# A change to a kernel

A Trainium2 kernel in raw Bass. Each change is traced through the code before it is run; then its result is given, and at the end why.

## The inputs

From the reference program:

~~~python
kernel_name = 'mk_decoder_postln_d2_seqx_r4_c6d460'
~~~

The reference program's inputs, by name, type and shape:

~~~text
x: float32 [4, 512, 512]
ctx_1024: float32 [4, 512, 256]
L0_attn_q_w: float32 [512, 512]
L0_attn_q_b: float32 [512]
L0_attn_k_w: float32 [512, 512]
L0_attn_k_b: float32 [512]
L0_attn_v_w: float32 [512, 512]
L0_attn_v_b: float32 [512]
L0_attn_o_w: float32 [512, 512]
L0_attn_o_b: float32 [512]
L0_xattn_in_proj_w: float32 [512, 256]
L0_xattn_conv_w: float32 [512, 1, 4]
L0_xattn_conv_b: float32 [512]
L0_xattn_x_proj_w: float32 [48, 512]
L0_xattn_dt_proj_w: float32 [512, 16]
L0_xattn_dt_proj_b: float32 [512]
L0_xattn_A_log: float32 [512, 16]
L0_xattn_D: float32 [512]
L0_ffn_w_fc: float32 [1280, 512]
L0_ffn_w_proj: float32 [512, 1280]
L1_attn_weight_qkv: float32 [768, 512]
L1_attn_weight_proj: float32 [512, 512]
L1_xattn_Wq: float32 [512, 2048]
L1_xattn_Wk: float32 [256, 2048]
L1_xattn_Wv: float32 [256, 2048]
L1_xattn_Wo: float32 [2048, 512]
L1_xattn_gq: float32 [128]
L1_xattn_gk: float32 [128]
L1_ffn_lut: float32 [16]
L1_ffn_gate_idx: int32 [1376, 512]
L1_ffn_up_idx: int32 [1376, 512]
L1_ffn_down_idx: int32 [512, 1376]
~~~

## The kernel

This version passes the check below. Parts that the changes do not touch are left out, as marked.

~~~python
from contextlib import ExitStack
import numpy as np
import concourse.bass as bass
from concourse import mybir
F32 = mybir.dt.float32
F32R = mybir.dt.float32r
I32 = mybir.dt.int32
U32 = mybir.dt.uint32
ALU = mybir.AluOpType
ACT = mybir.ActivationFunctionType
AX = mybir.AxisListType
P = 128
B, S, D = 4, 512, 512
KD = D // P
NT = S // P
CTX = 256
KC = CTX // P
# ... lines 18 to 26 left out
XH, XD = 16, 128
XI = XH * XD
# ... lines 29 to 40 left out
START = 1
STORED0 = 16
def after(c, per, k):
    return c * per + k
# ... lines 45 to 49 left out
    def __call__(self, name, shape, dt=F32):
        t = self.nc.alloc_sbuf_tensor_at(name, shape, dt, offset=self.at)
        size = 4
        for n in shape[1:]:
            size *= n
        self.at += (size + 31) // 32 * 32
        return t
def build(nc, io, stages=5):
# ... lines 58 to 63 stand in the diff
        def sem(name):
            sems.append(ctx.enter_context(nc.semaphore(name)))
            return sems[-1]
        bank = [ctx.enter_context(nc.psum_tensor(f"bank{i}", [P, 512], F32)) for i in range(8)]
        sb = Space(nc, 16512)
        ident = sb("ident", [P, P])
        ones = sb("ones", [P, P])
# ... lines 71 to 95 left out
        a_done = sem("a_done")
# ... lines 97 to 99 left out
        TILES4 = {}
        def list4(*names):
            for name in names:
                TILES4[name] = len(TILES4)
        list4(*[("k", 0, t) for t in range(NT)], *[("v", 0, t) for t in range(NT)], *[("x", k) for k in range(KD)],
              ("q", 0), ("kT", 0))
        for hh in range(XH):
# ... lines 107 to 133 left out
        PER_A = [28, 4 + KF0, 16, len(TILES4), 4 + KF1]
        RING = [2, 4, 4, 3, 4]
        PER_V = [16, 4, 4, 4 * XH + 4, KF1 + 4]
        PER_T = [8, 4, 4, 4, 4]
        A0, V0, T0 = ([sum(per[:n]) * B for n in range(6)] for per in (PER_A, PER_V, PER_T))
# ... lines 139 to 143 left out
        def ln_first(dve, T, k, free, psum, x, scalar=None):
# ... lines 145 to 147 left out
            else:
                dve.scalar_tensor_tensor(rsum[:, k, :], psum, scalar, x, ALU.mult, ALU.add)\
# ... lines 150 to 161 left out
        def ln_last(dve, T, k, dst):
            dve.wait_ge(ln_rstd, START + T + 1)
            dve.tensor_scalar(dst, rsum[:, k, :], mv[:, k, 0:1], rstd[:, k, 0:1],
                              ALU.subtract, ALU.mult).then_inc(ln_out, 1)
# ... lines 166 to 168 left out
        w_in = s1("w_in", [P, KC, DI])
# ... lines 170 to 175 left out
        A = s1("A", [P, KI, NST])
        ctxT = s1("ctxT", [P, KC, S])
# ... lines 178 to 246 left out
        s4 = Space(nc, shared_end)
        oT = s4("oT", [P, XH, S]); woh = s4("woh", [P, 2, D])
        oT_end = s4.at
        s5w = Space(nc, oT_end)
        v4 = s4("v4", [P, 2, NT, 4 * XD])
        kt4 = s4("kt4", [P, NT, 4 * XD])
        w_hi3 = Space(nc, s4.at)("w_hi3", [P, 2, D], F32R); q4 = s4("q4", [P, 2, S])
        sq = s4("sq", [P, S])
        w_lo3 = Space(nc, s4.at)("w_lo3", [P, 2, D], F32R); kr = s4("kr", [P, 2, S])
        rq = s4("rq", [P, 2, 2, 4]); kss = s4("kss", [P, NT, 4])
        o_hi3 = Space(nc, s4.at)("o_hi3", [P, 2, S], F32R); o_lo3 = Space(nc, s4.at + 2 * 4 * S)("o_lo3", [P, 2, S], F32R)
        p4 = s4("p4", [P, NT, S]); pT = s4("pT", [P, NT, S])
        sm4 = s4("sm4", [P, 16])
        lx = s4("lx", [P, LUT // 2], U32); le = s4("le", [P, LUT // 2], U32)
        idx = s4("idx", [P, UL], I32); msk = s4("msk", [P, 4, UL], I32); val = s4("val", [P, 8, UL])
        early_at = s4.at
# ... lines 263 to 271 stand in the diff
        ctx_rounded = sem("ctx_rounded"); ctx_split = sem("ctx_split"); x3_split = sem("x3_split")
        o_rounded = sem("o_rounded"); o_split = sem("o_split")
        GROUPS = XH // 4
        ctx4_loaded = sem("ctx4_loaded"); g2_ready = sem("g2_ready")
        wo_loaded = [sem("wo_loaded0"), sem("wo_loaded1")]; wo_used = sem("wo_used")
        rq_full = sem("rq_full"); rq_raw = sem("rq_raw"); rq_one = sem("rq_one"); rq_pow = sem("rq_pow")
        k_square = sem("k_square"); k_sum = sem("k_sum"); k_mean = sem("k_mean"); k_pow = sem("k_pow"); k_scaled = sem("k_scaled")
        max_ready = sem("max_ready"); nmax_ready = sem("nmax_ready"); p_exp = sem("p_exp")
        rs_ready = sem("rs_ready"); p_ready = sem("p_ready")
# ... lines 281 to 295 left out
        if max(s1.at, s5w.at, s4.at) > SBUF_END or s3.at > s3w_at or s3w.at > early_at or s5.at > oT_end:
            raise ValueError(f"too much: {s1.at} {s2.at} {s3.at} {s3w.at} {s4.at} {s5.at} {s5w.at}")
# ... lines 298 to 309 left out
        def _(sp):
# ... lines 311 to 350 left out
            if stages >= 2:
                sp.wait_ge(a_full, START + A0[0] + after(B - 1, PER_A[0], 24))
# ... lines 353 to 361 left out
            if stages >= 4:
# ... lines 363 to 366 left out
                def load_wxk(n):
                    g = n % GROUPS
                    sp.wait_ge(wxk_split, START + n)
                    sp.dma_start(wxk[:, :, :], io["Wk"].rearrange("(k p) n -> p k n", p=P)[:, :, g * 512:(g + 1) * 512])\
                        .then_inc(wxk_loaded, 16)
                def load_wxv(n):
                    g = n % GROUPS
                    sp.wait_ge(wxv_split, START + n)
                    sp.dma_start(wxv[:, :, :], io["Wv"].rearrange("(k p) n -> p k n", p=P)[:, :, g * 512:(g + 1) * 512])\
                        .then_inc(wxv_loaded, 16)
                def load_wxq(n):
                    hh = n % XH
                    if n >= 2:
# ... lines 380 to 385 stand in the diff
                load_wxq(0)
                load_wxq(1)
                for n, name in enumerate(("gq", "gk")):
                    sp.dma_start(g2[:, n:n + 1], io[name]).then_inc(stage_loaded[3], 16)
                sp.dma_start(lut[:, :], io["lut"].partition_broadcast(P)).then_inc(lut_in, 16)
                def store_unit(c, hh):
                    sp.dma_start(w_dram.rearrange("(u p n) -> u p n", p=P, n=UL)[bass.ds(c * XH + hh, 1), :, :]
# ... lines 393 to 398 left out
                for c in range(B):
                    for p in (c % 2,):
                        sp.wait_ge(stored, STORED0 + 48 * B)
                        load_chunk(3, c, p, rows_of)
                        if c == 0:
                            load_wxk(1)
                            load_wxv(1)
                        for hh in range(XH):
                            sp.wait_ge(lut_step, START + after(c, 19 * XH, 19 * hh))
                            sp.dma_start(idx[:, :], io["idx"][bass.ds(c * XH + hh, 1), :, :].rearrange("a p n -> p (a n)"))\
# ... lines 409 to 421 stand in the diff
                            load_wo(c, hh)
                        sp.wait_ge(lut_step, START + after(c, 19 * XH, 19 * XH))
                        store_unit(c, XH - 1)
                        for hh in range(2, XH):
                            load_wo(c, hh)
            if stages >= 5:
                for c in range(1, B):
# ... lines 429 to 431 left out
        def _(pe):
# ... lines 433 to 437 left out
            def a_bank(n, c, k):
                pe.wait_ge(a_done, START + A0[n] + after(c, PER_A[n], max(0, k + 1 - RING[n])))
                return bank[k % RING[n]]
            def a_ready(n, c, k):
                pe.wait_ge(a_done, START + A0[n] + after(c, PER_A[n], k + 1))
# ... lines 443 to 453 left out
            with pe.Fori(0, B // 2) as i:
                for p in range(2):
                    c = 2 * i + p
                    pe.wait_ge(ctx_loaded, START + 16 * (c + 1))
                    for et in range(KI):
                        d = a_bank(0, c, et)
                        group(d[:, :], [(w_in[:, k, et * P:(et + 1) * P], ctxT[:, k, :]) for k in range(KC)], a_full)
# ... lines 461 to 478 left out
                    def keys_values(g):
                        pe.wait_ge(a_done, START + after(c, PER_A[0], 24))
# ... lines 481 to 490 left out
                    def attend(g):
                        pe.wait_ge(a_done, START + A0[0] + after(c, PER_A[0], min(28, 27 + g)))
# ... lines 493 to 614 left out
            if stages >= 4:
# ... lines 616 to 622 left out
                for c in range(B):
                    for i, p in ((c // 2, c % 2),):
                        def bank4(*name):
                            k = TILES4[name]
                            pe.wait_ge(a_done, START + A0[3] + after(c, PER_A[3], max(0, k - 2)))
                            return bank[k % 3]
                        def three4(dst, pairs, inc):
                            for n, (l, r) in enumerate(pairs):
                                m = pe.matmul(dst, l, r, start=(n == 0), stop=(n == len(pairs) - 1))
                            m.then_inc(inc, 1)
                        def ready4(*name):
# ... lines 634 to 640 stand in the diff
                                three4(d[:, :], [p for k in range(KC) for p in (
# ... lines 642 to 655 stand in the diff
                                (wxq_hi[:, hh % 2, k, :], x_hi3[:, k, :]), (wxq_lo[:, hh % 2, k, :], x_hi3[:, k, :]),
                                (wxq_hi[:, hh % 2, k, :], x_lo3[:, k, :]))], a_full)
                        def turn_keys(hh):
                            pe.wait_ge(k_scaled, START + after(c, 16, 4 * (hh // 4) + 4))
                            d = bank4("kT", hh)
                            for t in range(NT):
                                m = pe.transpose(d[:, t * P:(t + 1) * P], kt4[:, t, (hh % 4) * P:(hh % 4 + 1) * P], ident[:, :])
# ... lines 663 to 674 left out
                        def turn_weights(hh):
                            pe.wait_ge(p_ready, START + after(c, 4 * XH, 4 * hh + 4))
                            for k in range(NT):
                                d = bank4("pT", hh, k)
                                for t in range(NT):
                                    m = pe.transpose(d[:, t * P:(t + 1) * P], p4[:, t, k * P:(k + 1) * P], ident[:, :])
# ... lines 681 to 714 left out
                        a_ready(3, c, PER_A[3] - 1)
# ... lines 716 to 741 left out
            if stages >= 5:
                def three(c, dst, w_hi, w_lo, f0, fw, inc):
                    for k in range(KD):
                        pe.wait_ge(a_done, START + A0[4] + after(c, PER_A[4], k + 1))
# ... lines 746 to 751 left out
                def gate_up(c, f, f0, fw):
# ... lines 753 to 755 left out
                    if f >= 2:
                        pe.wait_ge(a_done, START + A0[4] + after(c, PER_A[4], 4 + f - 1))
# ... lines 758 to 777 left out
                for c in range(B):
# ... lines 779 to 782 left out
                    if c + 1 < B:
                        pe.wait_ge(a_done, START + A0[4] + after(c, PER_A[4], PER_A[4]))
# ... lines 785 to 788 left out
        def _(act):
            def filled(n, c, k):
                act.wait_ge(a_full, START + A0[n] + after(c, PER_A[n], k + 1))
                return bank[k % RING[n]]
            def bring(dst, src, **more):
                act.activation(dst, src, ACT.Copy, **more).then_inc(a_done, 1)
# ... lines 795 to 798 left out
            with act.Fori(0, B // 2) as i:
                for p in range(2):
# ... lines 801 to 809 left out
                    def exp_relu(j, k, bias, minus):
                        d = filled(0, c, k)
                        act.wait_ge(qk_ready, START + after(c, 8, max(0, j - 1)))
                        act.activation(er[:, j % 2, 0, :], d[:, :], ACT.Relu, scale=-1.0, bias=minus).then_inc(neg_ready, 1)
                        act.activation(er[:, j % 2, 1, :], d[:, :], ACT.Relu, bias=bias)
                        act.wait_ge(neg_ready, START + after(c, 8, j + 1))
                        act.activation(er[:, j % 2, 0, :], er[:, j % 2, 0, :], ACT.Exp, scale=-1.0).then_inc(a_done, 1)
# ... lines 817 to 825 left out
                    act.activation(xdbl[:, :], bank[2][0:DTR + 2 * NST, :], ACT.Copy).then_inc(xdbl_copied, 1)
                    for et in range(KI):
                        d = filled(0, c, 12 + et)
                        act.activation(dt[:, et, :], d[:, :], ACT.Relu, bias=dtb[:, et:et + 1])
                        act.activation(e_t[:, et, :], d[:, :], ACT.Abs, bias=dtb[:, et:et + 1]).then_inc(a_done, 1)
                    for et in range(KI):
                        act.wait_ge(a_done, START + A0[0] + after(c, PER_A[0], 12 + et + 1))
                        act.activation(e_t[:, et, :], e_t[:, et, :], ACT.Exp, scale=-1.0).then_inc(sp_e, 1)
# ... lines 834 to 836 left out
                    for U in range(NU):
# ... lines 838 to 840 left out
                        for n in range(2):
                            act.wait_ge(scanned, START + after(c, 2 * NU, max(0, 2 * U + n - 1)))
                            act.activation(bank[2 + n][:, :], dt[:, et, :], ACT.Exp,
                                           scale=A[:, et, 2 * w + n:2 * w + n + 1]).then_inc(dA_ready, 1)
# ... lines 845 to 859 left out
            if stages >= 2:
# ... lines 861 to 874 left out
                for c in range(B):
                    for p in (c % 2,):
                        def rounded(f):
                            act.wait_ge(h2_ready, START + after(c, KF0, f + 1))
                            act.activation(h_hi[:, f, :], h2[:, f % 2, :], ACT.Copy).then_inc(h_rounded, 1)
                        for f in range(KF0):
                            d = filled(1, c, 4 + f)
                            act.wait_ge(h2_ready, START + after(c, KF0, max(0, f - 1)))
                            act.activation(hr[:, f % 2, :], d[:, :], ACT.Relu, scale=am[:, 1, 0:1]).then_inc(a_done, 1)
# ... lines 884 to 888 left out
            if stages >= 3:
                act.wait_ge(a_full, START + A0[2])
# ... lines 891 to 906 left out
                def exps(c, b):
                    s = sce[:, b * H0:(b + 1) * H0, 0:b + 1]
                    act.wait_ge(sm_sub, START + after(c, B, b + 1))
                    act.activation(s, s, ACT.Exp, scale=float(HD) ** -0.5).then_inc(sm_exp, 1)
# ... lines 911 to 940 left out
            if stages >= 4:
                act.wait_ge(stage_loaded[3], START + L0[3])
                for c in range(B):
                    for p in (c % 2,):
                        def got(*name):
                            k = TILES4[name]
                            act.wait_ge(a_full, START + A0[3] + after(c, PER_A[3], k + 1))
# ... lines 948 to 957 left out
                            act.activation(sq[:, :], d, ACT.Square)
                            bring(q4[:, hh % 2, :], d)
                        def turned_keys(hh):
                            act.wait_ge(g2_ready, START + 1)
                            bring(kr[:, hh % 2, :], got("kT", hh), scale=g2[:, 2:3])
                        def exps(hh):
                            for t in range(NT):
# ... lines 965 to 981 stand in the diff
                        def round_out(hh):
                            act.wait_ge(wo_loaded[hh % 2], START + 16 * after(c, XH // 2, hh // 2 + 1))
                            if hh >= 2:
                                act.wait_ge(wo_used, START + after(c, XH - 1, hh - 1))
                            act.wait_ge(a_done, START + A0[3] + after(c, PER_A[3], TILES4["o", hh] + 1))
                            act.activation(o_hi3[:, hh % 2, :], oT[:, hh, :], ACT.Copy)
                            act.activation(w_hi3[:, hh % 2, :], woh[:, hh % 2, :], ACT.Copy).then_inc(o_rounded, 1)
                        if c == 0:
                            round_ctx(0)
                            round_wxk(0)
                            round_wxv(0)
                            round_wxq(0)
                            round_wxq(1)
# ... lines 995 to 997 left out
                            bring(x_hi3[:, k, :], got("x", k))
                        queries(0)
                        turned_keys(0)
                        for hh in range(XH):
                            exps(hh)
                            if hh + 1 < XH:
# ... lines 1004 to 1015 stand in the diff
                                turned_keys(hh + 1)
                            for k in range(NT):
                                bring(pT[:, k, :], got("pT", hh, k))
                            if hh % 4 == 2 and hh // 4 < 3:
                                keys(hh // 4 + 1)
                            if hh == 12 and c + 1 < B:
# ... lines 1022 to 1029 left out
            if stages >= 5:
                act.wait_ge(a_done, START + A0[4])
                act.wait_ge(w_out, START + 16 * UNITS)
                act.wait_ge(p_ready, START + B * 4 * XH)
# ... lines 1034 to 1040 left out
                def y_turned(c):
                    for k in range(KD):
                        act.wait_ge(a_full, START + A0[4] + after(c, PER_A[4], k + 1))
# ... lines 1044 to 1047 left out
                for j, (n, k) in enumerate(slices):
# ... lines 1049 to 1051 left out
                    act.activation((wg_hi, wu_hi)[n][:, k, :], (wg, wu)[n][:, k, :], ACT.Copy).then_inc(w_rounded, 1)
# ... lines 1053 to 1056 left out
                for c in range(B):
                    for f, f0, fw in tiles(F1):
                        act.wait_ge(a_full, START + A0[4] + after(c, PER_A[4], 4 + f + 1))
                        act.wait_ge(h5_ready, START + after(c, KF1, max(0, f - 1)))
                        act.activation(sg[0:fw, f % 2, :], bank[f % 2][0:fw, :], ACT.Silu).then_inc(a_done, 1)
                        if c == 0:
# ... lines 1063 to 1065 left out
                            act.activation(wdn_hi[0:fw, f, :], wdn[0:fw, f, :], ACT.Copy).then_inc(down_rounded, 1)
# ... lines 1067 to 1073 left out
                        act.activation(h5_hi[0:fw, f % HR5, :], h5[0:fw, f % 2, :], ACT.Copy).then_inc(h5_rounded, 1)
# ... lines 1075 to 1077 left out
        def _(dve):
# ... lines 1079 to 1096 left out
            dve.tensor_scalar(A[:, :, :], A[:, :, :], -1.0, None, ALU.mult).then_inc(A_neg, 1)
            dve.tensor_scalar(qbn[:, :], qb[:, :], -1.0, None, ALU.mult).then_inc(A_neg, 1)
            dve.wait_ge(consts_in, START + 48)
            with dve.Fori(0, B // 2) as i:
                for p in range(2):
                    c = 2 * i + p
                    for et in range(KI):
                        cv = h[:, et // 2, et % 2, :]
                        dve.wait_ge(a_done, START + A0[0] + after(c, PER_A[0], et + 1))
                        dve.wait_ge(y_added, START + after(c, NU, 0))
                        dve.tensor_scalar(cv, xpad[:, et, KW - 1:KW - 1 + S], cw[:, et, KW - 1:KW], None, ALU.mult)\
                            .then_inc(conv_step, 1)
                        for j in range(KW - 2, -1, -1):
                            dve.wait_ge(conv_step, START + after(c, 3 * KI, 3 * et + KW - 1 - j))
                            dve.scalar_tensor_tensor(cv, xpad[:, et, j:j + S], cw[:, et, j:j + 1], cv, ALU.mult, ALU.add)\
                                .then_inc(conv_step if j else conv_done, 1)
                    def elu(j):
                        dve.wait_ge(a_done, START + A0[0] + after(c, PER_A[0], (8 if j < KD else 12) + j + 1))
# ... lines 1115 to 1118 left out
                    for et in range(KI):
# ... lines 1120 to 1122 left out
                        dve.scalar_tensor_tensor(rest_of(et), rest_of(et), -1.0, e_t[:, et, :], ALU.mult, ALU.add)\
# ... lines 1124 to 1130 left out
                    def unit(U):
# ... lines 1132 to 1134 left out
                        for n in range(2):
                            dve.wait_ge(dA_ready, START + after(c, 2 * NU, 2 * U + n + 1))
                            dve.tensor_tensor_scan(h[:, s, n, :], bank[2 + n][:, :], h[:, s, n, :], 0.0,
                                                   ALU.mult, ALU.add).then_inc(scanned, 1)
# ... lines 1139 to 1141 left out
                        dve.tensor_tensor(h[:, s, :, :], h[:, s, :, :], Cb[:, w % 2, :, :], ALU.mult).then_inc(hC_ready, 1)
                    def y_total(et):
                        dve.wait_ge(y_added, START + after(c, NU, NU - KI + et + 1))
                        dve.scalar_tensor_tensor(yacc[:, et, :], u[:, et, :], Dc[:, et:et + 1], bank[4 + et][:, :],
                                                 ALU.mult, ALU.add).then_inc(y_sum, 1)
                    for U in range(NU):
# ... lines 1148 to 1150 left out
                        if U in (13, 15):
                            for g in (U - 13, U - 12):
                                b = bank[g % 2]
                                dve.wait_ge(v_full, START + after(c, PER_V[0], g + 1))
                                dve.tensor_tensor(kvb[:, g, :], b[:, 0:P], blockmask[:, :], ALU.mult).then_inc(kv_ready, 1)
                                dve.tensor_scalar(ksb[:, g, :], hmask[:, g, :], b[:, P:P + 1], None, ALU.mult).then_inc(kv_ready, 1)
# ... lines 1157 to 1161 left out
                        if U in (23, 25):
                            for g in (U - 23, U - 22):
                                dve.wait_ge(v_full, START + after(c, PER_V[0], 4 + g + 1))
                                dve.wait_ge(a_done, START + A0[0] + after(c, PER_A[0], 24 + g + 1))
                                dve.tensor_tensor(attnT[:, g, :], bank[g % 2][:, :], er[:, g // 2, g % 2, :], ALU.mult)\
# ... lines 1167 to 1179 left out
                    for et in range(KI):
                        dve.wait_ge(y_sum, START + after(c, KI, et + 1))
                        dve.wait_ge(silu_ready, START + after(c, KI, et + 1))
                        dve.tensor_tensor(yacc[:, et, :], yacc[:, et, :], xT[:, et, :], ALU.mult).then_inc(y_gated, 1)
                    norms(0, c, lambda t: bank[2 + t % 2][:, :], lambda t: x1[:, t, :], lambda t: xo[:, t, :], 4, 12)
            if stages >= 2:
                def x_rest(c):
                    for k in range(KD):
                        dve.wait_ge(a_done, START + A0[1] + after(c, PER_A[1], k + 1))
                        dve.tensor_tensor(x_lo[:, k, :], bank[k][:, :], x_hi[:, k, :], ALU.subtract).then_inc(x_split, 1)
                dve.wait_ge(abs_all, START + 1)
                dve.tensor_scalar(am[:, 1, 0:2], bank[6][:, 0:2], 1.0 / (D * F0), 1e-5, ALU.mult, ALU.max).then_inc(thr_set, 1)
                dve.wait_ge(thr_set, START + 1)
                dve.tensor_scalar(am[:, 1, 2:4], am[:, 1, 0:2], 0.7, None, ALU.mult).then_inc(thr_set, 1)
                dve.wait_ge(thr_set, START + 2)
                dve.tensor_scalar(am[:, 0, 2:4], am[:, 1, 2:4], -1.0, None, ALU.mult).then_inc(thr_set, 1)
                dve.wait_ge(thr_set, START + 3)
                for n, w, q in ((0, w1, q1), (1, w2, q2)):
# ... lines 1198 to 1204 left out
                    dve.scalar_tensor_tensor(q[:, :, :].rearrange("p k n -> p (k n)"), wf, am[:, 1, 2 + n:3 + n], tneg[:, :],
                                             ALU.is_gt, ALU.subtract).then_inc(tern, 1)
                for c in range(B):
                    for p in (c % 2,):
                        def rest(f):
                            dve.wait_ge(h_rounded, START + after(c, KF0, f + 1))
                            dve.tensor_tensor(h_lo[:, f, :], h2[:, f % 2, :], h_hi[:, f, :], ALU.subtract).then_inc(h_ready, 1)
                        for f in range(KF0):
                            dve.wait_ge(a_done, START + A0[1] + after(c, PER_A[1], 4 + f + 1))
                            dve.wait_ge(h_ready, START + after(c, KF0, max(0, f - 1)))
                            dve.tensor_tensor(h2[:, f % 2, :], hr[:, f % 2, :], hr[:, f % 2, :], ALU.mult).then_inc(h2_ready, 1)
# ... lines 1216 to 1223 left out
            if stages >= 3:
                dve.wait_ge(stage_loaded[2], START + L0[2])
                for c in range(B):
                    for p in (c % 2,):
                        def scores(c, b):
# ... lines 1229 to 1241 left out
                            dve.tensor_tensor(sce[:, b * H0:(b + 1) * H0, 0:b + 1], s,
                                              m.rearrange("p (n a) -> p n a", a=1).to_broadcast([P, H0, b + 1]),
                                              ALU.subtract).then_inc(sm_sub, 1)
                        def attend(c, b):
# ... lines 1246 to 1251 left out
                            dve.tensor_tensor(s, s, r.rearrange("p (n a) -> p n a", a=1).to_broadcast([P, H0, b + 1]),
                                              ALU.mult).then_inc(p3_ready, 1)
                            if c:
                                dve.wait_ge(a_done, START + A0[2] + TILES3["at", c - 1, b] + 1)
                            dve.wait_ge(p3_ready, START + after(c, B, b + 1))
                            dst = at3[:, b, :].rearrange("p (g r d) -> p g r d", g=KVH, r=QPK)
                            dve.tensor_tensor(dst, weight(b, 0), part(c, 0, (QPK + 1) * HD, 1).to_broadcast([P, KVH, QPK, HD]), ALU.mult)\
# ... lines 1259 to 1299 left out
            if stages >= 4:
                dve.wait_ge(stage_loaded[3], START + L0[3])
                dve.tensor_tensor(g2[:, 2:3], g2[:, 0:1], g2[:, 1:2], ALU.mult).then_inc(g2_ready, 1)
# ... lines 1303 to 1327 left out
                def split_weights():
                    for k in range(KD):
                        dve.wait_ge(w_rounded, START + k + 1)
                        dve.tensor_tensor(wg_lo[:, k, :], wg[:, k, :], wg_hi[:, k, :], ALU.subtract).then_inc(gate_split, 1)
                    for k in range(KD):
                        dve.wait_ge(w_rounded, START + KD + k + 1)
                        dve.tensor_tensor(wu_lo[:, k, :], wu[:, k, :], wu_hi[:, k, :], ALU.subtract).then_inc(up_split, 1)
                def y_rest(c):
                    for k in range(KD):
                        dve.wait_ge(a_done, START + A0[4] + after(c, PER_A[4], k + 1))
                        dve.tensor_tensor(y_lo[:, k, :], bank[k][:, :], y_hi[:, k, :], ALU.subtract).then_inc(y_split, 1)
                for c in range(B):
                    for p in (c % 2,):
                        def key_norms(g):
                            for t in range(NT):
                                n = 4 * g + t
                                dve.wait_ge(a_done, START + A0[3] + after(c, PER_A[3], TILES4["k", g, t] + 1))
                                dve.wait_ge(k_sum, START + after(c, 16, max(0, n - 1)))
                                dve.wait_ge(ln_out, START + T0[3] + after(c, 4, 0))
                                dve.tensor_tensor(rsum[:, t % 2, :], kt4[:, t, :], kt4[:, t, :], ALU.mult).then_inc(k_square, 1)
                                dve.wait_ge(k_square, START + after(c, 16, n + 1))
                                dve.tensor_reduce(kss[:, t, :], rsum[:, t % 2, :].rearrange("p (n d) -> p n d", d=XD), AX.X, ALU.add)\
                                    .then_inc(k_sum, 1)
                            dve.wait_ge(k_sum, START + after(c, 16, 4 * g + 4))
                            dve.tensor_scalar(kss[:, :, :], kss[:, :, :], 1.0 / XD, LN_EPS, ALU.mult, ALU.add).then_inc(k_mean, 1)
                        def key_scale(g):
                            dve.wait_ge(k_pow, START + after(c, 4, g + 1))
                            for t in range(NT):
                                v = kt4[:, t, :].rearrange("p (n d) -> p n d", d=XD)
                                dve.tensor_tensor(v, v, kss[:, t, :].rearrange("p (n a) -> p n a", a=1).to_broadcast([P, 4, XD]),
                                                  ALU.mult).then_inc(k_scaled, 1)
                        def query_mean(hh):
# ... lines 1360 to 1365 stand in the diff
                        def x3_rest():
                            for k in range(KD):
                                dve.wait_ge(a_done, START + A0[3] + after(c, PER_A[3], TILES4["x", k] + 1))
                                dve.tensor_tensor(x_lo3[:, k, :], bank[TILES4["x", k] % 3][:, :], x_hi3[:, k, :], ALU.subtract).then_inc(x3_split, 1)
                        def out_rest(hh):
                            dve.wait_ge(o_rounded, START + after(c, XH, hh + 1))
                            dve.tensor_tensor(o_lo3[:, hh % 2, :], oT[:, hh, :], o_hi3[:, hh % 2, :], ALU.subtract)
# ... lines 1373 to 1378 stand in the diff
                        query_mean(0)
                        for hh in range(XH):
                            for t in range(NT):
                                n = 4 * hh + t
                                dve.wait_ge(v_full, START + V0[3] + after(c, PER_V[3], n + 1))
                                dve.tensor_reduce(sm4[:, t:t + 1], bank[4 + t][:, :], AX.X, ALU.max).then_inc(max_ready, 1)
                                if t == 0:
                                    dve.wait_ge(rq_pow, START + after(c, XH, hh + 1))
                                dve.wait_ge(max_ready, START + after(c, 4 * XH, n + 1))
                                dve.scalar_tensor_tensor(sm4[:, 4 + t:5 + t], sm4[:, t:t + 1], -1.0, rq[:, hh % 2, 1, t:t + 1],
                                                         ALU.mult, ALU.mult).then_inc(nmax_ready, 1)
                            for t in range(NT):
# ... lines 1391 to 1401 stand in the diff
                                key_norms(hh // 4 + 1)
                            if hh == 12 and c + 1 < B:
                                ctx_rest(c + 1)
                        if c < B - 1:
                            for hh in range(XH):
                                out_rest(hh)
                        if c == B - 1 and stages >= 5:
# ... lines 1409 to 1413 left out
            if stages >= 5:
                for c in range(B):
                    for p in (c % 2,):
                        for f, f0, fw in tiles(F1):
                            dve.wait_ge(a_done, START + A0[4] + after(c, PER_A[4], 4 + f + 1))
                            dve.wait_ge(v_full, START + V0[4] + after(c, PER_V[4], f + 1))
                            dve.tensor_tensor(h5[0:fw, f % 2, :], bank[2 + f % 2][0:fw, :], sg[0:fw, f % 2, :], ALU.mult).then_inc(h5_ready, 1)
                            if c == 0:
                                dve.wait_ge(down_rounded, START + f + 1)
                                dve.tensor_tensor(wdn_lo[0:fw, f, :], wdn[0:fw, f, :], wdn_hi[0:fw, f, :], ALU.subtract)\
                                    .then_inc(down_split, 1)
                            dve.wait_ge(h5_rounded, START + after(c, KF1, f + 1))
                            dve.tensor_tensor(h5_lo[0:fw, f % HR5, :], h5[0:fw, f % 2, :], h5_hi[0:fw, f % HR5, :], ALU.subtract)\
# ... lines 1427 to 1432 left out
        def _(pool):
# ... lines 1434 to 1442 left out
            with pool.Fori(0, B // 2) as i:
                for p in range(2):
                    c = 2 * i + p
                    for et in range(KI):
                        pool.wait_ge(dt_ready, START + after(c, KI, et + 1))
                        pool.wait_ge(u_ready, START + after(c, KI, KI))
                        pool.tensor_tensor(du[:, et, :], dt[:, et, :], u[:, et, :], ALU.mult).then_inc(du_ready, 1)
                    def input_of(U):
# ... lines 1451 to 1457 left out
                        pool.tensor_tensor(h[:, U % HR, :, :], du[:, et:et + 1, :].to_broadcast([P, 2, S]),
                                           Bb[:, w % 2, :, :], ALU.mult).then_inc(dBu_ready, 1)
# ... lines 1460 to 1469 left out
            def scores_of(c, b):
                for a in range(b + 1):
                    m = pairs_to(b) + a
                    if a == 0:
                        pool.wait_ge(a_done, START + A0[2] + TILES3["qkv", c, b, 1] + 1)
                    pool.wait_ge(sc_ready, START + after(c, PAIRS, max(0, m - 1)))
                    pool.tensor_tensor(prod[:, m % 2, :, :, :], part(c, b, 0, QPK),
                                       part(c, a, QPK * HD, 1).to_broadcast([P, KVH, QPK, HD]), ALU.mult).then_inc(pr_ready, 1)
            def values_of(c, b):
                for a in range(1, b + 1):
# ... lines 1480 to 1482 left out
                    pool.tensor_tensor(pv[:, m % 2, :, :, :], weight(b, a),
                                       part(c, a, (QPK + 1) * HD, 1).to_broadcast([P, KVH, QPK, HD]), ALU.mult).then_inc(pv_ready, 1)
            def attention(c):
# ... lines 1486 to 1495 left out
                    scores_of(c + 1, 0)
                ln_pool(pool, T0[2] + after(c, PER_T[2], 1), 1)
                if c + 1 < B:
                    scores_of(c + 1, 1)
                ln_pool(pool, T0[2] + after(c, PER_T[2], 2), 0)
                if c + 1 < B:
                    values_of(c + 1, 1)
# ... lines 1503 to 1527 stand in the diff
                    pool.wait_ge(rq_raw, START + after(c, XH, hh + 1))
                    pool.tensor_tensor(r[:, 0, :], r[:, 0, :], mhalf[:, 0:4], ALU.pow).then_inc(rq_one, 1)
                    pool.wait_ge(rq_one, START + after(c, XH, hh + 1))
                    hold(pool)
# ... lines 1532 to 1543 stand in the diff
            for n in range(1, min(stages, 5)):
                if n == 2:
                    for c in range(B):
                        attention(c)
                    continue
                if n == 3:
                    for c in range(B):
# ... lines 1551 to 1558 left out
def kernel(**inp):
# ... lines 1560 to 1586 left out
    io = {k: nc.dram_tensor(f"in_{k}", v.shape, mybir.dt.from_np(v.dtype), kind="ExternalInput").ap() for k, v in host.items()}
    io["out"] = nc.dram_tensor("out_x", [B, S, D], F32, kind="ExternalOutput").ap()
# ... lines 1589 to 1591 left out
~~~

## The check

Each version is built for the chip and then run in the instruction-level simulator with its race detector on. The run must end, and the outputs must be finite and agree with the reference within bounds. A version can fail by a data race, a semaphore race, a deadlock, NaN or inf, wrong values, a read of memory that it has not written, or a refusal by the build. The simulator fills memory that was never written with NaN and refuses most reads of bytes that still belong to an earlier tile. The race detector takes semaphore waits and drains, with what follows from them, as order. Queue order serves between TensorE's matmuls and transposes, except in the row-tile case below; on another engine it does not order a compute instruction's write after an earlier compute instruction's read, whatever the distance. It also counts as data races, when nothing orders them, two engines on one PSUM bank and 32-partition quadrant, reads included; two matmuls from different row tiles of one tiling mode into one bank and quadrant; and two Pool instructions in which different Q7 cores both read or both write the same 16 partitions, the cores being counted from each operand's start partition. A wait on an engine's compute instruction covers its earlier compute instructions. Most reads of SBUF or PSUM bytes last written under another tensor's name are refused, padding included.

## Change 1, to the kernel above

~~~diff
--- before.py
+++ after.py
@@ -58,6 +58,8 @@
     x_in, out = io["x"], io["out"]
     bc_dram = nc.dram_tensor("bc_dram", [B, 2, NST, S], F32).ap()
     w_dram = nc.dram_tensor("w_dram", [NIDX], F32).ap()
+    wq_dram = nc.dram_tensor("wq_dram", [XH, P, 2 * KD * P], F32).ap()
+    wkv_dram = nc.dram_tensor("wkv_dram", [XH // 4, 2, P, 2 * KC * 4 * XD], F32).ap()
     kept = [nc.dram_tensor(f"x{n}_dram", [B, S, D], F32).ap() for n in range(1, 6)]
     with ExitStack() as ctx:
         sems = []
@@ -263,9 +265,13 @@
         ctx4 = s4("ctx4", [P, KC, S]); g2 = s4("g2", [P, 4]); lut = s4("lut_sb", [P, LUT])
         ctx_hi = s4("ctx_hi", [P, KC, S], F32R); ctx_lo = s4("ctx_lo", [P, KC, S], F32R)
         x_hi3 = Space(nc, xT_at)("x_hi3", [P, KD, S], F32R); x_lo3 = s4("x_lo3", [P, KD, S], F32R)
-        wxq = s4("wxq", [P, 2, KD, P]); wxq_hi = s4("wxq_hi", [P, 2, KD, P], F32R); wxq_lo = s4("wxq_lo", [P, 2, KD, P], F32R)
-        wxk = s4("wxk", [P, KC, 4 * XD]); wxk_hi = s4("wxk_hi", [P, KC, 4 * XD], F32R); wxk_lo = s4("wxk_lo", [P, KC, 4 * XD], F32R)
-        wxv = s4("wxv", [P, KC, 4 * XD]); wxv_hi = s4("wxv_hi", [P, KC, 4 * XD], F32R); wxv_lo = s4("wxv_lo", [P, KC, 4 * XD], F32R)
+        wxq = s4("wxq", [P, 2, KD, P]); wxq_s = s4("wxq_s", [P, 2, 2, KD, P], F32R)
+        wxk = s4("wxk", [P, KC, 4 * XD]); wxk_s = s4("wxk_s", [P, 2, KC, 4 * XD], F32R)
+        wxv = s4("wxv", [P, KC, 4 * XD]); wxv_s = s4("wxv_s", [P, 2, KC, 4 * XD], F32R)
+        wxq_hi, wxq_lo = wxq_s[:, :, 0, :, :], wxq_s[:, :, 1, :, :]
+        wxk_hi, wxk_lo, wxv_hi, wxv_lo = wxk_s[:, 0, :, :], wxk_s[:, 1, :, :], wxv_s[:, 0, :, :], wxv_s[:, 1, :, :]
+        wxq_stored = [sem("wxq_stored0"), sem("wxq_stored1")]; wxk_stored = sem("wxk_stored"); wxv_stored = sem("wxv_stored")
+        wxq_back = [sem("wxq_back0"), sem("wxq_back1")]; wxk_back = sem("wxk_back"); wxv_back = sem("wxv_back")
         wxq_loaded = [sem("wxq_loaded0"), sem("wxq_loaded1")]; wxk_loaded = sem("wxk_loaded"); wxv_loaded = sem("wxv_loaded")
         wxq_rounded = sem("wxq_rounded"); wxk_rounded = sem("wxk_rounded"); wxv_rounded = sem("wxv_rounded")
         wxq_split = sem("wxq_split"); wxk_split = sem("wxk_split"); wxv_split = sem("wxv_split")
@@ -380,6 +386,30 @@
                         sp.wait_ge(wxq_split, START + n - 1)
                     sp.dma_start(wxq[:, n % 2, :, :], io["Wq"].rearrange("(k p) n -> p k n", p=P)[:, :, hh * P:(hh + 1) * P])\
                         .then_inc(wxq_loaded[n % 2], 16)
+                def store_wxq(n):
+                    sp.wait_ge(wxq_split, START + n + 1)
+                    sp.dma_start(wq_dram[n, :, :], wxq_s[:, n % 2, :, :, :].rearrange("p e k n -> p (e k n)").bitcast(F32)).then_inc(wxq_stored[n % 2], 16)
+                def store_wxkv(n):
+                    sp.wait_ge(wxv_split, START + n + 1)
+                    sp.dma_start(wkv_dram[n, 0, :, :], wxv_s[:, :, :, :].rearrange("p e k n -> p (e k n)").bitcast(F32)).then_inc(wxv_stored, 16)
+                    sp.wait_ge(wxk_split, START + n + 1)
+                    sp.dma_start(wkv_dram[n, 1, :, :], wxk_s[:, :, :, :].rearrange("p e k n -> p (e k n)").bitcast(F32)).then_inc(wxk_stored, 16)
+                def back_wxq(c, hh):
+                    if hh >= 2:
+                        sp.wait_ge(a_done, START + A0[3] + after(c, PER_A[3], TILES4["q", hh - 2] + 1))
+                    else:
+                        sp.wait_ge(a_done, START + A0[3] + after(c - 1, PER_A[3], TILES4["q", XH + hh - 2] + 1))
+                    sp.wait_ge(wxq_stored[hh % 2], START + 16 * (XH // 2))
+                    sp.dma_start(wxq_s[:, hh % 2, :, :, :].rearrange("p e k n -> p (e k n)").bitcast(F32), wq_dram[hh, :, :]).then_inc(wxq_back[hh % 2], 16)
+                def back_wxkv(c, g):
+                    if g:
+                        sp.wait_ge(a_done, START + A0[3] + after(c, PER_A[3], max(TILES4["v", g - 1, 3], TILES4["k", g - 1, 3]) + 1))
+                    else:
+                        sp.wait_ge(a_done, START + A0[3] + after(c - 1, PER_A[3], TILES4["k", GROUPS - 1, 3] + 1))
+                    sp.wait_ge(wxv_stored, START + 16 * GROUPS)
+                    sp.dma_start(wxv_s[:, :, :, :].rearrange("p e k n -> p (e k n)").bitcast(F32), wkv_dram[g, 0, :, :]).then_inc(wxv_back, 16)
+                    sp.wait_ge(wxk_stored, START + 16 * GROUPS)
+                    sp.dma_start(wxk_s[:, :, :, :].rearrange("p e k n -> p (e k n)").bitcast(F32), wkv_dram[g, 1, :, :]).then_inc(wxk_back, 16)
                 load_ctx(0)
                 load_wxk(0)
                 load_wxv(0)
@@ -409,13 +439,29 @@
                                 .then_inc(idx_in, 16)
                             if hh:
                                 store_unit(c, hh - 1)
-                            if after(c, XH, hh + 2) < B * XH:
-                                load_wxq(after(c, XH, hh + 2))
+                            if c == 0:
+                                if hh == 0:
+                                    store_wxq(0)
+                                    store_wxkv(0)
+                                if hh + 1 < XH:
+                                    store_wxq(hh + 1)
+                                if hh + 2 < XH:
+                                    load_wxq(hh + 2)
+                                if hh % 4 == 3 and hh // 4 + 1 < GROUPS:
+                                    store_wxkv(hh // 4 + 1)
+                                if hh % 4 == 3 and hh // 4 + 2 < GROUPS:
+                                    load_wxv(hh // 4 + 2)
+                                    load_wxk(hh // 4 + 2)
+                            if c + (hh + 2) // XH in range(1, B):
+                                back_wxq(c + (hh + 2) // XH, (hh + 2) % XH)
                             if hh == 0 and c + 1 < B:
                                 load_ctx(c + 1)
-                            if hh % 4 == 3 and after(c, GROUPS, hh // 4 + 2) < B * GROUPS:
-                                load_wxv(after(c, GROUPS, hh // 4 + 2))
-                                load_wxk(after(c, GROUPS, hh // 4 + 2))
+                            if hh == 0 and c:
+                                back_wxkv(c, 1)
+                            if hh in (3, 7) and c:
+                                back_wxkv(c, hh // 4 + 2)
+                            if hh == 12 and c + 1 < B:
+                                back_wxkv(c + 1, 0)
                         if c == B - 1 and stages >= 5:
                             load_chunk(4, 0, 0, rows_of)
                         for hh in range(2):
@@ -634,7 +680,10 @@
                             a_ready(3, c, TILES4[name])
                         def keys(g):
                             pe.wait_ge(ctx_split, START + c + 1)
-                            pe.wait_ge(wxk_split, START + after(c, GROUPS, g + 1))
+                            if c:
+                                pe.wait_ge(wxk_back, START + 16 * after(c - 1, GROUPS, g + 1))
+                            else:
+                                pe.wait_ge(wxk_split, START + g + 1)
                             for t in range(NT):
                                 d = bank4("k", g, t)
                                 tt = slice(t * P, (t + 1) * P)
@@ -642,14 +691,20 @@
                                     (ctx_hi[:, k, tt], wxk_hi[:, k, :]), (ctx_hi[:, k, tt], wxk_lo[:, k, :]), (ctx_lo[:, k, tt], wxk_hi[:, k, :]))], a_full)
                         def values(g):
                             pe.wait_ge(ctx_split, START + c + 1)
-                            pe.wait_ge(wxv_split, START + after(c, GROUPS, g + 1))
+                            if c:
+                                pe.wait_ge(wxv_back, START + 16 * after(c - 1, GROUPS, g + 1))
+                            else:
+                                pe.wait_ge(wxv_split, START + g + 1)
                             for t in range(NT):
                                 d = bank4("v", g, t)
                                 tt = slice(t * P, (t + 1) * P)
                                 three4(d[:, :], [p for k in range(KC) for p in (
                                     (ctx_hi[:, k, tt], wxv_hi[:, k, :]), (ctx_hi[:, k, tt], wxv_lo[:, k, :]), (ctx_lo[:, k, tt], wxv_hi[:, k, :]))], a_full)
                         def queries(hh):
-                            pe.wait_ge(wxq_split, START + after(c, XH, hh + 1))
+                            if c:
+                                pe.wait_ge(wxq_back[hh % 2], START + 16 * after(c - 1, XH // 2, hh // 2 + 1))
+                            else:
+                                pe.wait_ge(wxq_split, START + hh + 1)
                             pe.wait_ge(x3_split, START + after(c, KD, KD))
                             d = bank4("q", hh)
                             three4(d[:, :], [p for k in range(KD) for p in (
@@ -965,17 +1020,23 @@
                                 act.wait_ge(nmax_ready, START + after(c, 4 * XH, 4 * hh + t + 1))
                                 act.activation(p4[:, t, :], bank[4 + t][:, :], ACT.Exp, bias=sm4[:, 4 + t:5 + t],
                                                scale=rq[:, hh % 2, 1, t:t + 1], accum_out=sm4[:, 8 + t:9 + t]).then_inc(p_exp, 1)
+                        def scales(hh):
+                            for t in range(NT):
+                                act.wait_ge(rs_ready, START + after(c, 4 * XH, 4 * hh + t + 1))
+                                act.activation(p4[:, t, :], p4[:, t, :], ACT.Copy, scale=sm4[:, 12 + t:13 + t]).then_inc(p_ready, 1)
                         def round_wxq(n):
                             act.wait_ge(wxq_loaded[n % 2], START + 16 * (n // 2 + 1))
+                            if n >= 2:
+                                act.wait_ge(wxq_stored[n % 2], START + 16 * (n // 2))
                             act.activation(wxq_hi[:, n % 2, :, :], wxq[:, n % 2, :, :], ACT.Copy).then_inc(wxq_rounded, 1)
                         def round_wxk(n):
                             act.wait_ge(wxk_loaded, START + 16 * (n + 1))
-                            act.wait_ge(wxk_split, START + n)
-                            act.activation(wxk_hi[:, :, :], wxk[:, :, :], ACT.Copy).then_inc(wxk_rounded, 1)
+                            act.wait_ge(wxk_stored, START + 16 * n)
+                            act.activation(wxk_hi, wxk[:, :, :], ACT.Copy).then_inc(wxk_rounded, 1)
                         def round_wxv(n):
                             act.wait_ge(wxv_loaded, START + 16 * (n + 1))
-                            act.wait_ge(wxv_split, START + n)
-                            act.activation(wxv_hi[:, :, :], wxv[:, :, :], ACT.Copy).then_inc(wxv_rounded, 1)
+                            act.wait_ge(wxv_stored, START + 16 * n)
+                            act.activation(wxv_hi, wxv[:, :, :], ACT.Copy).then_inc(wxv_rounded, 1)
                         def round_ctx(n):
                             act.wait_ge(ctx4_loaded, START + 16 * (n + 1))
                             act.activation(ctx_hi[:, :, :], ctx4[:, :, :], ACT.Copy).then_inc(ctx_rounded, 1)
@@ -1004,12 +1065,13 @@
                                 queries(hh + 1)
                             if hh:
                                 bring(oT[:, hh - 1, :], got("o", hh - 1))
-                            if after(c, XH, hh + 2) < B * XH:
-                                round_wxq(after(c, XH, hh + 2))
-                            if hh % 4 == 0 and after(c, GROUPS, hh // 4 + 1) < B * GROUPS:
-                                round_wxv(after(c, GROUPS, hh // 4 + 1))
-                            if hh % 4 == 1 and after(c, GROUPS, hh // 4 + 1) < B * GROUPS:
-                                round_wxk(after(c, GROUPS, hh // 4 + 1))
+                            scales(hh)
+                            if c == 0 and hh + 2 < XH:
+                                round_wxq(hh + 2)
+                            if c == 0 and hh % 4 == 0 and hh // 4 + 1 < GROUPS:
+                                round_wxv(hh // 4 + 1)
+                            if c == 0 and hh % 4 == 1 and hh // 4 + 1 < GROUPS:
+                                round_wxk(hh // 4 + 1)
                             if hh % 4 == 1 and hh // 4 < 3:
                                 values(hh // 4 + 1)
                             if hh + 1 < XH:
@@ -1360,6 +1422,15 @@
                             dve.wait_ge(rq_full, START + after(c, XH, hh + 1))
                             dve.wait_ge(p_exp, START + after(c, 4 * XH, max(0, 4 * hh - 4)))
                             dve.tensor_scalar(rq[:, hh % 2, 0, :], bank[3][:, 0:4], 1.0 / XD, LN_EPS, ALU.mult, ALU.add).then_inc(rq_raw, 1)
+                        def wxq_rest(n):
+                            dve.wait_ge(wxq_rounded, START + n + 1)
+                            dve.tensor_tensor(wxq_lo[:, n % 2, :, :], wxq[:, n % 2, :, :], wxq_hi[:, n % 2, :, :], ALU.subtract).then_inc(wxq_split, 1)
+                        def wxk_rest(n):
+                            dve.wait_ge(wxk_rounded, START + n + 1)
+                            dve.tensor_tensor(wxk_lo, wxk[:, :, :], wxk_hi, ALU.subtract).then_inc(wxk_split, 1)
+                        def wxv_rest(n):
+                            dve.wait_ge(wxv_rounded, START + n + 1)
+                            dve.tensor_tensor(wxv_lo, wxv[:, :, :], wxv_hi, ALU.subtract).then_inc(wxv_split, 1)
                         def ctx_rest(n):
                             dve.wait_ge(ctx_rounded, START + n + 1)
                             dve.tensor_tensor(ctx_lo[:, :, :], ctx4[:, :, :], ctx_hi[:, :, :], ALU.subtract).then_inc(ctx_split, 1)
@@ -1373,6 +1444,10 @@
                             dve.tensor_tensor(w_lo3[:, hh % 2, :], woh[:, hh % 2, :], w_hi3[:, hh % 2, :], ALU.subtract).then_inc(o_split, 1)
                         if c == 0:
                             ctx_rest(0)
+                            wxk_rest(0)
+                            wxv_rest(0)
+                            wxq_rest(0)
+                            wxq_rest(1)
                         key_norms(0)
                         x3_rest()
                         key_scale(0)
@@ -1391,11 +1466,15 @@
                                 n = 4 * hh + t
                                 dve.wait_ge(p_exp, START + after(c, 4 * XH, n + 1))
                                 dve.reciprocal(sm4[:, 12 + t:13 + t], sm4[:, 8 + t:9 + t]).then_inc(rs_ready, 1)
-                                dve.wait_ge(rs_ready, START + after(c, 4 * XH, n + 1))
-                                dve.tensor_scalar(p4[:, t, :], p4[:, t, :], sm4[:, 12 + t:13 + t], None, ALU.mult).then_inc(p_ready, 1)
+                            if c == 0 and hh + 2 < XH:
+                                wxq_rest(hh + 2)
                             if hh % 4 == 3 and hh < XH - 1:
                                 key_scale(hh // 4 + 1)
                             look_up(c, hh)
+                            if c == 0 and hh % 4 == 0 and hh // 4 + 1 < GROUPS:
+                                wxv_rest(hh // 4 + 1)
+                            if c == 0 and hh % 4 == 1 and hh // 4 + 1 < GROUPS:
+                                wxk_rest(hh // 4 + 1)
                             if hh + 1 < XH:
                                 query_mean(hh + 1)
                             if hh % 4 == 2 and hh // 4 < 3:
@@ -1503,25 +1582,11 @@
                     scores_of(c + 1, 2)
                 ln_pool(pool, T0[2] + after(c, PER_T[2], 3), 1)
                 store_chunk(2, c)
-            def wxq_rest(n):
-                pool.wait_ge(wxq_rounded, START + n + 1)
-                pool.tensor_tensor(wxq_lo[:, n % 2, :, :], wxq[:, n % 2, :, :], wxq_hi[:, n % 2, :, :], ALU.subtract).then_inc(wxq_split, 1)
-            def wxk_rest(n):
-                pool.wait_ge(wxk_rounded, START + n + 1)
-                pool.tensor_tensor(wxk_lo[:, :, :], wxk[:, :, :], wxk_hi[:, :, :], ALU.subtract).then_inc(wxk_split, 1)
-            def wxv_rest(n):
-                pool.wait_ge(wxv_rounded, START + n + 1)
-                pool.tensor_tensor(wxv_lo[:, :, :], wxv[:, :, :], wxv_hi[:, :, :], ALU.subtract).then_inc(wxv_split, 1)
             def cross(c):
                 def key_rms(g):
                     pool.wait_ge(k_mean, START + after(c, 4, g + 1))
                     kf = kss[:, :, :].rearrange("p t n -> p (t n)")
                     pool.tensor_tensor(kf, kf, mhalf[:, :], ALU.pow).then_inc(k_pow, 1)
-                if c == 0:
-                    wxk_rest(0)
-                    wxv_rest(0)
-                    wxq_rest(0)
-                    wxq_rest(1)
                 key_rms(0)
                 for hh in range(XH):
                     r = rq[:, hh % 2]
@@ -1532,12 +1597,6 @@
                     pool.tensor_scalar(r[:, 1, :], r[:, 0, :], float(XD) ** -0.5, None, ALU.mult).then_inc(rq_pow, 1)
                     if hh % 4 == 3 and hh < XH - 1:
                         key_rms(hh // 4 + 1)
-                    if after(c, XH, hh + 2) < B * XH:
-                        wxq_rest(after(c, XH, hh + 2))
-                    if hh % 4 == 0 and after(c, GROUPS, hh // 4 + 1) < B * GROUPS:
-                        wxv_rest(after(c, GROUPS, hh // 4 + 1))
-                    if hh % 4 == 1 and after(c, GROUPS, hh // 4 + 1) < B * GROUPS:
-                        wxk_rest(after(c, GROUPS, hh // 4 + 1))
                 for t in range(NT):
                     ln_pool(pool, T0[3] + after(c, PER_T[3], t), t % 2)
                 store_chunk(3, c)
~~~

### Trace

1. The diff, hunk by hunk.
- Two DRAM scratch tensors: `wq_dram` [16, 128, 1024] and `wkv_dram` [4, 2, 128, 2048].
- The hi and lo tensors merge into `wxq_s`, `wxk_s`, `wxv_s`, with hi and lo as views; eight new `*_stored` and `*_back` semaphores.
- SP gains `store_wxq`, `store_wxkv`, `back_wxq`, `back_wxkv`.
- SP loop: chunk 0 loads and stores; later chunks reload the split weights.
- PE `keys`, `values`, `queries` wait on `*_back` when c > 0.
- ACT gains `scales` (writes `p4`, increments `p_ready`); `round_*` wait on `*_stored` instead of `*_split`.
- ACT loop calls `scales(hh)`; `round_wxq`, `round_wxk` and `round_wxv` are called only for c = 0.
- DVE gains the `*_rest` subtractions and loses the `p4` scaling with its `rs_ready` wait.
- Pool loses the `*_rest` functions, their `*_rounded` waits and their calls.

2. Space, shapes, legality. `wxq_s` is 2·2·4·128·4 = 8192 bytes, equal to hi plus lo before; `wxk_s` and `wxv_s` are 2·2·512·4 = 8192 each, also unchanged. The flattened slot of `wxq_s` has 2·4·128 = 1024 elements and `wxk_s` has 2048, matching the DRAM rows. The Trainium skill, "DMA: Bandwidth & Descriptors", states that a float32r destination always casts and that casting needs GpSimd; `.bitcast(F32)` makes both sides float32, so SP issues a plain copy. The semaphore total cannot be formed from the printed lines; eight are added.

3. First writers. In chunk 0 ACT writes the hi view and DVE the lo view, both under the `*_s` name. `store_wxq(n)` waits `wxq_split >= START + n + 1`; that DVE instruction waited on `wxq_rounded`, so both halves are written. SP stores n = 0 and 1 at hh = 0 and n = 15 at hh = 14; K/V groups 0, 1, 2, 3 at hh = 0, 3, 7, 11. Every DRAM row has a writer.

4. Query slots in chunk 0. Can `round_wxq(n)` overwrite a slot still being stored? It waits `wxq_stored[n % 2] >= START + 16 * (n // 2)`: n = 2 needs 17 (store 0), n = 15 needs 113 (stores 1 to 13, seven of them). The PE read of head n − 2 is covered because ACT has already run `queries(n - 2)`, whose `got` waits on `a_full`. Store n waits on split n, which follows round n, which follows store n − 2, so one DMA at a time is on each semaphore.

5. K/V in chunk 0. `round_wxv(1)` at hh = 0 needs `wxv_stored >= 17`, `round_wxk(1)` at hh = 1 needs `wxk_stored >= 17`. The removed `wxk_split >= START + n` is implied, since store n − 1 waited for it. PE reads of group n − 1 precede ACT's `values` and `keys` copies for that group, which run at hh = 4n − 7 and 4n − 6, or before the loop.

6. Cycles through SP in chunk 0. At hh = 0 SP blocks only on splits that DVE issues before its loop. At hh ≥ 1 SP issues the `idx` DMA first, then waits for `wxq_split >= START + hh + 2`, produced by `wxq_rest(hh + 1)` in DVE iteration hh − 1, before `look_up`. That needs `round_wxq(hh + 1)`, which needs store hh − 1 and load hh + 1, both issued by SP iteration hh − 1 or earlier. `store_wxkv(1)` at hh = 3 needs `wxk_rest(1)` from DVE iteration 1. `load_wxv(2)` follows it and feeds the round at hh = 4. Each wait points to earlier work.

7. `back_wxq`. The condition first holds at c = 0, hh = 14, giving `back_wxq(1, 0)`; it last holds at c = 3, hh = 13, giving (3, 15). (1, 0) waits for tile ("q", 14) of chunk 0, brought in ACT iteration 13, and for `wxq_stored[0] >= 129`, all eight even stores. (1, 1) waits for ("q", 15) and store 15. PE waits 17 for (1, 0) and START + 16·(16 + 8) = 385 for (3, 15), matching 24 reloads per parity. Reload hh waits for the PE tile hh − 2, which itself waited for the previous reload on that semaphore, so the counts are unambiguous.

8. `back_wxkv`. The order is (1,0) at c = 0, hh = 12; (1,1), (1,2), (1,3) at hh = 0, 3, 7; then (2,0). PE waits 17, 33, 49, 65, 81, which agrees. For g = 0 the wait names only ("k", 3, 3) of the previous chunk. Is the last read of `wxv_s` covered? ACT runs `values(3)` at hh = 9 and `keys(3)` at hh = 10, and `a_done` counts in ACT order, so the k tile is the later one. For g = 1, SP at hh = 0 needs the group 0 tiles, which depend on reload (c, 0) from the previous chunk. For g = 2, SP at hh = 3 needs `keys(1)` from ACT iteration 2, and ACT first needs group 2 at hh = 5. The first reload also waits for all four stores (65), the last issued at hh = 11.

9. `scales(hh)`, the moved write of `p4`. It waits `rs_ready >= START + after(c, 64, 4·hh + t + 1)`: 2 for the first tile, 257 for the last. The reciprocal waited on `p_exp`, so the Exp write of `p4[:, t]` and the sum in `sm4[:, 8 + t]` are complete. `p_ready` keeps four increments per head, now from ACT alone. The operands are SBUF fp32 with a [128, 1] scale, the form `turned_keys` uses with `scale=g2[:, 2:3]` on Copy, and the Trainium skill, "ScalarE: Activation LUTs", allows a per-partition pointer as scale.

10. Neighbours of `scales`. Can the reciprocal of head hh + 1 overwrite `sm4[:, 12 + t]` before ACT reads it? It waits on `p_exp` from `exps(hh + 1)`, a later ACT instruction, which covers the earlier read. Can `exps(hh + 1)` overwrite `p4` early? ACT first runs `bring(pT...)` through `got("pT", hh, k)`, which follows PE transposes that waited on `p_ready >= 4·hh + 4`. Can its accumulator write to `sm4[:, 8 + t]` pass the reciprocal's read? ACT waited on `rs_ready` for all four t in `scales(hh)`, which orders it.

11. Cycle through `scales`. It sits after `queries(hh + 1)` and `bring(oT[hh - 1])` on ACT. PE's `turn_weights(hh)` waits on `p_ready`; if it came before ("q", hh + 1) or ("o", hh − 1) on PE there would be a cycle. `a_done` thresholds come from `TILES4`, so ACT's bring order is the tile order, and those two tiles precede ("pT", hh, k). The PE loop is left out. In the other direction, DVE's reciprocals need only `exps(hh)`, and `wxq_rest(hh + 2)` comes after them, waiting on a round that follows `scales(hh)`.

12. Values. The lo parts are the same fp32 subtraction on DVE, whose two inputs both start at partition 0. The reloads return the same bytes for each head and group. The scaling remains an fp32 multiply by the reciprocal.

13. Weighing. No traced wait is short, ambiguous or cyclic. The riskiest new access is the reload into `wxv_s` for g = 0, closed by `sp.wait_ge(a_done, ... TILES4["k", GROUPS - 1, 3] + 1)` together with `sp.wait_ge(wxv_stored, START + 16 * GROUPS)`. The remaining risk lies in the unprinted PE order and in the builder's handling of the bitcast views. The forecast is that the version passes.

Verdict before the run: it passes the check (chance of passing: 72 in 100).

### Result

The version passed the check. It also gave the right result on a Trainium2 chip.

## Why change 1 passed

A near version was refused by the build:

~~~text
ValueError: only gpsimd can initiate dmas that cast (dtypes that differ, or float32r to float32r), but attempted to cast in_=AP(tensor=SBTensorHandle(name='wxq_s_147', shape=VecI64([128, 2, 2, 4, 128]), dtype=dt.float32r, base_partition=0, manual_sbuf_range=(183840, 192032), manual_base_name='wxq_s', donated_from=None), offset=0, ap=[[2048, 128], [1, 1024]], const_val=None, runtime_checks=(), dep_tracking_offset=None) to out=AP(tensor=DRamTensorHandle(name='wq_dram', shape=VecI64([16, 128, 1024]), dtype=dt.float32r, base_partition=0, manual_sbuf_range=None, manual_base_name=None, donated_from=None), offset=0, ap=[[1024, 128], [1, 1024]], const_val=None, runtime_checks=(), dep_tracking_offset [cut]
~~~

From that version to this one:

~~~diff
--- before.py
+++ after.py
@@ -59,6 +59,6 @@
     bc_dram = nc.dram_tensor("bc_dram", [B, 2, NST, S], F32).ap()
     w_dram = nc.dram_tensor("w_dram", [NIDX], F32).ap()
-    wq_dram = nc.dram_tensor("wq_dram", [XH, P, 2 * KD * P], F32R).ap()
-    wkv_dram = nc.dram_tensor("wkv_dram", [XH // 4, 2, P, 2 * KC * 4 * XD], F32R).ap()
+    wq_dram = nc.dram_tensor("wq_dram", [XH, P, 2 * KD * P], F32).ap()
+    wkv_dram = nc.dram_tensor("wkv_dram", [XH // 4, 2, P, 2 * KC * 4 * XD], F32).ap()
     kept = [nc.dram_tensor(f"x{n}_dram", [B, S, D], F32).ap() for n in range(1, 6)]
     with ExitStack() as ctx:
@@ -271,5 +271,5 @@
         wxq_hi, wxq_lo = wxq_s[:, :, 0, :, :], wxq_s[:, :, 1, :, :]
         wxk_hi, wxk_lo, wxv_hi, wxv_lo = wxk_s[:, 0, :, :], wxk_s[:, 1, :, :], wxv_s[:, 0, :, :], wxv_s[:, 1, :, :]
-        wxq_stored = sem("wxq_stored"); wxk_stored = sem("wxk_stored"); wxv_stored = sem("wxv_stored")
+        wxq_stored = [sem("wxq_stored0"), sem("wxq_stored1")]; wxk_stored = sem("wxk_stored"); wxv_stored = sem("wxv_stored")
         wxq_back = [sem("wxq_back0"), sem("wxq_back1")]; wxk_back = sem("wxk_back"); wxv_back = sem("wxv_back")
         wxq_loaded = [sem("wxq_loaded0"), sem("wxq_loaded1")]; wxk_loaded = sem("wxk_loaded"); wxv_loaded = sem("wxv_loaded")
@@ -389,10 +389,10 @@
                 def store_wxq(n):
                     sp.wait_ge(wxq_split, START + n + 1)
-                    sp.dma_start(wq_dram[n, :, :], wxq_s[:, n % 2, :, :, :].rearrange("p e k n -> p (e k n)")).then_inc(wxq_stored, 16)
+                    sp.dma_start(wq_dram[n, :, :], wxq_s[:, n % 2, :, :, :].rearrange("p e k n -> p (e k n)").bitcast(F32)).then_inc(wxq_stored[n % 2], 16)
                 def store_wxkv(n):
                     sp.wait_ge(wxv_split, START + n + 1)
-                    sp.dma_start(wkv_dram[n, 0, :, :], wxv_s[:, :, :, :].rearrange("p e k n -> p (e k n)")).then_inc(wxv_stored, 16)
+                    sp.dma_start(wkv_dram[n, 0, :, :], wxv_s[:, :, :, :].rearrange("p e k n -> p (e k n)").bitcast(F32)).then_inc(wxv_stored, 16)
                     sp.wait_ge(wxk_split, START + n + 1)
-                    sp.dma_start(wkv_dram[n, 1, :, :], wxk_s[:, :, :, :].rearrange("p e k n -> p (e k n)")).then_inc(wxk_stored, 16)
+                    sp.dma_start(wkv_dram[n, 1, :, :], wxk_s[:, :, :, :].rearrange("p e k n -> p (e k n)").bitcast(F32)).then_inc(wxk_stored, 16)
                 def back_wxq(c, hh):
                     if hh >= 2:
@@ -400,6 +400,6 @@
                     else:
                         sp.wait_ge(a_done, START + A0[3] + after(c - 1, PER_A[3], TILES4["q", XH + hh - 2] + 1))
-                    sp.wait_ge(wxq_stored, START + 16 * XH)
-                    sp.dma_start(wxq_s[:, hh % 2, :, :, :].rearrange("p e k n -> p (e k n)"), wq_dram[hh, :, :]).then_inc(wxq_back[hh % 2], 16)
+                    sp.wait_ge(wxq_stored[hh % 2], START + 16 * (XH // 2))
+                    sp.dma_start(wxq_s[:, hh % 2, :, :, :].rearrange("p e k n -> p (e k n)").bitcast(F32), wq_dram[hh, :, :]).then_inc(wxq_back[hh % 2], 16)
                 def back_wxkv(c, g):
                     if g:
@@ -408,7 +408,7 @@
                         sp.wait_ge(a_done, START + A0[3] + after(c - 1, PER_A[3], TILES4["k", GROUPS - 1, 3] + 1))
                     sp.wait_ge(wxv_stored, START + 16 * GROUPS)
-                    sp.dma_start(wxv_s[:, :, :, :].rearrange("p e k n -> p (e k n)"), wkv_dram[g, 0, :, :]).then_inc(wxv_back, 16)
+                    sp.dma_start(wxv_s[:, :, :, :].rearrange("p e k n -> p (e k n)").bitcast(F32), wkv_dram[g, 0, :, :]).then_inc(wxv_back, 16)
                     sp.wait_ge(wxk_stored, START + 16 * GROUPS)
-                    sp.dma_start(wxk_s[:, :, :, :].rearrange("p e k n -> p (e k n)"), wkv_dram[g, 1, :, :]).then_inc(wxk_back, 16)
+                    sp.dma_start(wxk_s[:, :, :, :].rearrange("p e k n -> p (e k n)").bitcast(F32), wkv_dram[g, 1, :, :]).then_inc(wxk_back, 16)
                 load_ctx(0)
                 load_wxk(0)
@@ -1028,5 +1028,5 @@
                             act.wait_ge(wxq_loaded[n % 2], START + 16 * (n // 2 + 1))
                             if n >= 2:
-                                act.wait_ge(wxq_stored, START + 16 * (n - 1))
+                                act.wait_ge(wxq_stored[n % 2], START + 16 * (n // 2))
                             act.activation(wxq_hi[:, n % 2, :, :], wxq[:, n % 2, :, :], ACT.Copy).then_inc(wxq_rounded, 1)
                         def round_wxk(n):
~~~

The rule that decides the build comes from the message: only gpsimd may start a DMA that casts, and float32r to float32r counts as a cast. The Trainium skill, "DMA: Bandwidth & Descriptors", agrees: casting is GpSimd only, a float32r source is read as float32, and a float32r destination always casts. The near version declared `wq_dram` as `F32R` and had SP store `wxq_s` into it; the message names that pair, 1024 elements per partition, which is the DMA in `store_wxq`.

Here `wq_dram` and `wkv_dram` are `F32`, and the SBUF side of each of the six new `dma_start` lines carries `.bitcast(F32)`. All six are plain float32 copies that SP may issue. On the reloads the destination is the `F32R` tensor, so the bitcast is needed there by the same rule (not run separately).

The near version also had a single `wxq_stored`. Stores 0 and 1 can be in flight together, so `START + 16 * (n - 1)` = 17 at n = 2 could likely be met by mixed increments (not run). With `wxq_stored[n % 2]`, store n follows round n, which waits for store n − 2, leaving one DMA per semaphore in flight.

The trace in hindsight. One detail of step 1 is false: `round_wxq` had no `*_split` wait to replace and only gains its `wxq_stored` wait; the replacement holds for `round_wxk` and `round_wxv`. Step 2 decided it: "`.bitcast(F32)` makes both sides float32, so SP issues a plain copy", the very rule that refused the near version. Step 4 closed the second risk, one store in flight per parity semaphore; 113, 129, 385 and 257 recount correctly. Steps 4, 5 and 8 relied on the left-out bodies of ACT's `keys` and `values` and the left-out first lines of `queries`; step 6 on the left-out `look_up`; step 11 on the left-out PE loop and `TILES4` order. Step 9 leaned partly on the passing `turned_keys`. The result settles the PE order, the bitcast views and the semaphore count left open in step 2.

To carry over. When a change adds DMAs from SP or ACT that touch a float32r tensor, check the dtype of both access patterns: dtypes that differ, or a float32r destination, count as a cast, which only gpsimd may start; here `.bitcast(F32)` on the SBUF side makes both sides float32. Check also that two DMAs that can be in flight together do not share a semaphore waited on at a partial count.
